# A change to a kernel

A Trainium2 kernel in Tile. Each change is traced through the code before it is run; then its result is given, and at the end why.

## The inputs

From the reference program:

~~~python
kernel_name = 'mk_decoder_postln_d1_seqx_r4_c090d8'
~~~

The reference program's inputs, by name, type and shape:

~~~text
x: float32 [4, 512, 512]
ctx_2048: float32 [4, 64, 512]
L0_attn_Wq: float32 [512, 512]
L0_attn_Wk: float32 [512, 512]
L0_attn_Wv: float32 [512, 512]
L0_attn_Wo: float32 [512, 512]
L0_xattn_ln_w: float32 [512]
L0_xattn_ln_b: float32 [512]
L0_xattn_wq: float32 [2048, 512]
L0_xattn_wq_scale: float32 []
L0_xattn_q_in_scale: float32 [512]
L0_xattn_wqx: float32 [2048, 512]
L0_xattn_wqx_scale: float32 []
L0_xattn_qx_in_scale: float32 [512]
L0_xattn_wk: float32 [1024, 512]
L0_xattn_wk_scale: float32 []
L0_xattn_k_in_scale: float32 [512]
L0_xattn_wv: float32 [1024, 512]
L0_xattn_wv_scale: float32 []
L0_xattn_v_in_scale: float32 [512]
L0_xattn_w_kv_x: float32 [2048, 512]
L0_xattn_qln_w: float32 [128]
L0_xattn_qln_b: float32 [128]
L0_xattn_kln_w: float32 [128]
L0_xattn_kln_b: float32 [128]
L0_xattn_qxln_w: float32 [128]
L0_xattn_qxln_b: float32 [128]
L0_xattn_kxln_w: float32 [128]
L0_xattn_kxln_b: float32 [128]
L0_xattn_wproj: float32 [512, 4096]
L0_xattn_proj_w_scale: float32 []
L0_xattn_proj_in_scale: float32 []
L0_xattn_proj_smooth: float32 [4096]
L0_ffn_w_gate_up: float32 [4096, 512]
L0_ffn_w_down: float32 [512, 2048]
~~~

## The kernel

This version passes the check below. Parts that the changes do not touch are left out, as marked.

~~~python
import math
from contextlib import ExitStack
import concourse.bass as bass
import concourse.tile as tile
from concourse import mybir
from concourse._compat import with_exitstack
from concourse.masks import make_identity
F32 = mybir.dt.float32
BF16 = mybir.dt.bfloat16
I32 = mybir.dt.int32
U16 = mybir.dt.uint16
F32R = mybir.dt.float32r
AF = mybir.ActivationFunctionType
ALU = mybir.AluOpType
AX = mybir.AxisListType
PSUM = bass.MemoryType.PSUM
P = 128
B, S, C = 4, 512, 512
SC = 64
NT = B * S // P
TPB = S // P
KC = C // P
G, HPG, D = 8, 2, 128
NH = G * HPG
F = 2048
FC = F // P
EPS = 1e-5
RND = 1.5 * 2.0**23
LN_W, LN_B = 0, 4
IN_SCALE = 8
SMOOTH = 24
QLN_W, QLN_B, QXLN_W, QXLN_B, KLN_W, KLN_B, KXLN_W, KXLN_B = range(56, 64)
NPAR = 64
WQ_S, WQX_S, WK_S, WV_S, PW_S, PIN_S = range(6)
# ... lines 35 to 53 left out
):
    nc = tc.nc
    sm_scale = 1.0 / math.sqrt(D)
    GP = G // 2
    nc.scalar.preload_act_table_set("natural_log_exp_and_others")
    def pool_in(stack, name, bufs, **kw):
        return stack.enter_context(tc.tile_pool(name=name, bufs=bufs, **kw))
    L, R = dict(side="left", reuse_waits="tile"), dict(side="right", reuse_waits="tile")
# ... lines 62 to 65 left out
    ident = const.tile([P, P], F32, name="ident")
    make_identity(nc, ident)
    nhalf = const.tile([P, 8], F32, name="nhalf")
    nc.vector.memset(nhalf, -0.5)
    x1d = [keep.tile([P, C], F32, name=f"x1d{t}", tag=f"x1d{t}") for t in range(NT)]
    x2d = [keep.tile([P, C], F32, name=f"x2d{t}", tag=f"x2d{t}") for t in range(NT)]
    def load_x(b, src, queue=nc.gpsimd, pool=xres):
        xb = [pool.tile([P, C], F32, name="x", tag="x") for _ in range(TPB)]
        for i in range(TPB):
            queue.dma_start(xb[i], src(b * TPB + i))
        return xb
    def rstd_of(var, scale=1.0):
        n = var.shape[1]
        y = small.tile([P, n], F32, name="rstd", tag=f"rstd{n}")
        nc.gpsimd.tensor_scalar(y, var, scale, EPS, ALU.mult, ALU.add)
        nc.gpsimd.tensor_tensor(y, y, nhalf[:, :n], ALU.pow)
        return y
    def transpose4(dst, src, idn):
        for c in range(4):
            nc.tensor.transpose(dst[:, c, :], src[:, c * P : (c + 1) * P], idn)
    par_t = const.tile([P, NPAR], F32, name="par_t")
    scal_t = const.tile([P, 6], F32, name="scal_t")
    inv_t = const.tile([P, SMOOTH + 2 * NH - IN_SCALE], F32, name="inv_t")
    psc_t = const.tile([P, 1], F32, name="psc_t")
    lsc_t = const.tile([P, 16], F32, name="lsc_t")
    qp_t = const.tile([P, 4], F32, name="qp_t")
    mag_t = const.tile([P, 48], F32, name="mag_t")
    tsc_t = const.tile([P, 2], F32, name="tsc_t")
    tinv_t = const.tile([P, 2], F32, name="tinv_t")
    rest_t = const.tile([P, 4 * G], F32, name="rest_t")
    flag_t = const.tile([P, 1], I32, name="flag_t")
    nrnd = const.tile([P, 1], F32, name="nrnd")
    nc.vector.memset(nrnd, -RND)
    ones = const.tile([P, P], F32, name="ones")
    nc.vector.memset(ones, 1.0)
    ident_h = const.tile([P, P], BF16, name="ident_h")
    nc.vector.tensor_copy(ident_h, ident)
    fqp = hat = lnp = quants = ps_mm = ps_t = ps_s = None
    def open_inputs(stack, right):
        nonlocal fqp, lnp, quants
        fqp = pool_in(stack, "fqp", 1)
        lnp = pool_in(stack, "lnp", 4)
        quants = pool_in(right, "quants", 4, **R)
# ... lines 109 to 111 left out
    class Later:
        def __init__(self):
            self.todo, self.slot = [], 0
        def add(self, ready, due, cost, f):
            at = sum(1 for e in self.todo if e[0] <= self.slot + due)
            self.todo.insert(at, (self.slot + due, self.slot + ready, cost, f))
        def run(self, room):
            for e in list(self.todo):
                due, ready, cost, f = e
                if ready <= self.slot and (room > 0 or due <= self.slot):
                    self.todo.remove(e)
                    room -= cost
                    f()
    later = Later()
    early = []
    def run_early():
        while early:
            early.pop(0)()
    def ln_statistics(t, i, st6, mv):
        nc.vector.bn_stats(st6[:, i, :], t)
        nc.vector.bn_aggr(mv[:, i, :], st6[:, i, :])
    def ln_tiles():
        return [small.tile([P, TPB, k], F32, name=f"x_ln{k}", tag=f"x_ln{k}", bufs=3) for k in (6, 2)]
    def ln_apply(mv, src, dst, then, due=3):
        y = rstd_of(mv[:, :, 1])
        def apply(t):
            nc.vector.tensor_scalar(
                dst[t], src[t], mv[:, t, 0:1], y[:, t : t + 1], ALU.subtract, ALU.mult
            )
            then(t)
        for t in range(TPB):
            later.add(1, due, 0.6, lambda t=t: apply(t))
    def round_later(y, dst, due):
        n = y.shape[1]
        add, ms = later.add, []
        def exponent():
            ms.append(fqp.tile([P, n], BF16, name="fq_m", bufs=2))
            nc.vector.tensor_scalar(
                ms[0].bitcast(U16), y.bitcast(U16), 0x7F80, None, ALU.bitwise_and)
# ... lines 151 to 157 left out
    class Inputs:
        def __init__(self, b, xb=None, then=lambda t: None):
            xb = xb or load_x(b, lambda t: x1d[t], nc.sync)
            xbs[b] = xb
            self.qa = qas[b] = {}
            self.lns = [None] * KC
            self.xh = xh = [hat.tile([P, C], F32, name="xh", tag="hat") for _ in range(TPB)]
            ln = ln_tiles()
            for i in range(TPB):
                later.add(1, 2, 0.9, lambda i=i: ln_statistics(xb[i], i, *ln))
            later.add(1, 2, 0.0, lambda: ln_apply(ln[1], xb, xh, then))
        def turn(self, c):
            pt = ps_t.tile([P, 4, P], F32, name="pt", tag="pt")
            for i in range(TPB):
                nc.tensor.transpose(pt[:, i, :], self.xh[i][:, c * P : (c + 1) * P], ident)
            def copy():
                ln = self.lns[c] = lnp.tile([P, S], F32, name="lnT")
                nc.scalar.activation(
                    ln, pt.rearrange("p i s -> p (i s)"), AF.Identity,
                    scale=par_t[:, LN_W + c : LN_W + c + 1], bias=par_t[:, LN_B + c : LN_B + c + 1],
                )
            early.append(copy)
        def quantise(self, w, c0, due=1):
            def begin():
                if c0 == 0:
                    self.qa[w] = quants.tile([P, KC, S], F32R, name="qa", tag="qa")
                y = fqp.tile([P, 2 * S], BF16, name="fq_y", bufs=4)
                for j in range(2):
                    col = 4 * w + c0 + j
                    nc.scalar.activation(
                        y[:, j * S : (j + 1) * S], self.lns[c0 + j], AF.Copy,
                        scale=inv_t[:, col : col + 1],
                    )
                round_later(y, self.qa[w][:, c0 : c0 + 2, :].rearrange("p c s -> p (c s)"), due)
            early.append(begin)
    wl_d = {
        (gp, w, c): keep.tile([P, 2, C], F32, name="wl_d", tag=f"wl{gp}_{w}_{c}")
        for gp in range(GP) for w in range(3) for c in range(KC)
    }
    wb_d = [keep.tile([P, 8, C], BF16, name="wb_d", tag=f"wb{gp}") for gp in range(GP)]
    kx_d = {(pr, g): keep.tile([P, P], F32, name="kx_d", tag=f"kx{pr}_{g}") for pr in range(2) for g in range(G)}
    vx_d = {(pr, g): keep.tile([P, D], F32, name="vx_d", tag=f"vx{pr}_{g}") for pr in range(2) for g in range(G)}
# ... lines 200 to 208 left out
    w_q, w_k, w_vT, w_o = (wA.tile([P, KC, C], F32, name=n, tag=n) for n in ("wq1", "wk1", "wvT", "wo1"))
    nc.gpsimd.dma_start(par_t, par)
    nc.gpsimd.dma_start(scal_t, scal.broadcast_to([P, 6]))
    def derive_params():
        nc.vector.reciprocal(inv_t, par_t[:, IN_SCALE : SMOOTH + 2 * NH])
        nc.vector.tensor_tensor(
            psc_t, scal_t[:, PIN_S : PIN_S + 1], scal_t[:, PW_S : PW_S + 1], ALU.mult
        )
        for w in range(4):
            nc.vector.tensor_scalar(
                lsc_t[:, 4 * w : 4 * w + 4], par_t[:, IN_SCALE + 4 * w : IN_SCALE + 4 * w + 4],
                scal_t[:, w : w + 1], None, ALU.mult,
            )
        nc.vector.tensor_scalar(qp_t, par_t[:, QLN_W : QXLN_B + 1], sm_scale, None, ALU.mult)
    def act(name):
        return actA.tile([P, 4, C], F32, name=name, tag="act")
    def product(lhs, rhs, n=C):
        ps = psA.tile([P, C], F32, name="psA_", tag="psA")
        for c in range(4):
            nc.tensor.matmul(ps[:, :n], lhsT=lhs(c), rhs=rhs(c), start=(c == 0), stop=(c == 3))
        return ps[:, :n]
    class Feature:
        def __init__(self, b):
            self.b = b
            self.xb = load_x(b, lambda t: x[t * P : (t + 1) * P, :], nc.sync, xA if b == 2 else xres)
        def gram(self):
            self.g = act("gram")
            for r in range(KC):
                yield lambda: product(
                    lambda i: self.xb[i][:, r * P : (r + 1) * P], lambda i: self.xb[i][:, r * P :],
                    C - r * P,
                ), lambda ps: nc.scalar.copy(self.g[:, r, r * P :], ps)
        def gram_by_rows(self):
            self.g = act("gram")
            def products():
                ps = [psA.tile([P, C], F32, name="psA_", tag="psA") for _ in range(KC)]
                for i in range(TPB):
                    for r in range(KC):
                        nc.tensor.matmul(
                            ps[r][:, : C - r * P], lhsT=self.xb[i][:, r * P : (r + 1) * P],
                            rhs=self.xb[i][:, r * P :], start=(i == 0), stop=(i == TPB - 1),
                        )
                return ps
            def copies(ps):
                for r in range(KC):
                    nc.scalar.copy(self.g[:, r, r * P :], ps[r][:, : C - r * P])
            yield products, copies
        def mirror(self, r, at_once=False):
            pt = ps_t.tile([P, 4, P], F32, name="ptA", tag="pt")
            for c in range(r):
                nc.tensor.transpose(pt[:, c, :], self.g[:, c, r * P : (r + 1) * P], ident)
            def copy():
                nc.vector.tensor_copy(
                    self.g[:, r, : r * P], pt[:, :r, :].rearrange("p c s -> p (c s)")
                )
            if at_once:
                copy()
            else:
                early.append(copy)
        def turn(self, i):
            if i == 0:
                self.xT = act("xT")
            turn_rows(self.xb[i], self.xT, i)
        def chain(self, name, lhs, rhs):
            dst = act(name)
            setattr(self, name, dst)
            for f in range(KC)[:: -1 if name == "h" else 1]:
                yield lambda: product(
                    lambda e: lhs[:, e, f * P : (f + 1) * P], lambda e: rhs[:, e, :]
                ), lambda ps: nc.scalar.copy(dst[:, f, :], ps)
        def scores(self):
            self.a = act("a1")
            def softmax(e, ps):
                nm = small.tile([P, 1], F32, name="nm")
                rs = small.tile([P, 1], F32, name="rsum")
                a = self.a[:, e, :]
                nc.vector.tensor_reduce(nm, ps, AX.X, ALU.max)
                nc.vector.tensor_scalar(nm, nm, -0.25, None, ALU.mult)
                nc.scalar.activation(a, ps, AF.Exp, bias=nm, scale=0.25, accum_out=rs)
                def quotients():
                    nc.vector.reciprocal(rs, rs)
                    nc.gpsimd.tensor_scalar(a, a, rs, 1.0, ALU.mult, ALU.mult)
                early.append(quotients)
# ... lines 292 to 295 left out
        def output(self):
            ln, due = ln_tiles(), 2 if self.b + 1 < B else 26
            def add(i, ps):
                nc.vector.tensor_tensor(self.xb[i], ps, self.xb[i], ALU.add)
                later.add(0, due, 0.9, lambda: ln_statistics(self.xb[i], i, *ln))
                if i == TPB - 1:
                    later.add(0, due, 0.0, lambda: ln_apply(ln[1], self.xb, self.xb, store, due + 1))
            def store(i):
                nc.sync.dma_start(x1d[self.b * TPB + i], self.xb[i])
                if i == TPB - 1 and self.b == 0:
                    later.add(0, 1, 0.0, first_inputs)
            for i in range(TPB):
# ... lines 308 to 310 left out
    def turn_rows(src, dst, i):
        pt = ps_t.tile([P, 4, P], F32, name="ptA", tag="pt")
        transpose4(pt, src, ident)
        early.append(lambda: nc.vector.tensor_copy(dst[:, :, i * P : (i + 1) * P], pt))
    def first_inputs():
        done = []
        def then(t):
            done.append(t)
            if len(done) == TPB:
                steps.extend(lambda c=c: new.turn(c) for c in range(KC))
                for w in (2, 3, 0, 1):
                    for c in (0, 2):
                        steps.extend((lambda w=w, c=c: new.quantise(w, c), lambda: None))
        new = Inputs(0, fa[0].xb, then)
    def prepare_linear(gp, w, c):
        gs = slice(2 * gp, 2 * gp + 2)
        r = prep.tile([P, 4, D], F32, name="wr", bufs=WR)
        if w < 2:
            src = wqkv[gs, :, c, QX0 * w : QX0 * w + 256].rearrange("g p n -> p g n")
            nc.sync.dma_start(r.rearrange("p (g h) d -> p g (h d)", g=2), src)
        else:
            for j in range(2):
                src = wqkv[gs, :, c, K0 + j * D : K0 + (j + 1) * D]
                nc.sync.dma_start(r[:, 2 * j : 2 * j + 2, :], src.rearrange("g p n -> p g n"))
        m = 4 if w < 2 else 2
        def center():
            mean = small.tile([P, m], F32, name="w_mean", tag=f"w_mean{m}")
            nc.vector.tensor_reduce(mean, r[:, :m, :], AX.X, ALU.add)
            nc.vector.scalar_tensor_tensor(
                r[:, :m, :], mean.unsqueeze(2).broadcast_to([P, m, D]), -1.0 / D, r[:, :m, :],
                ALU.mult, ALU.add,
            )
            early.append(first)
        def parts():
            for j, n, k in ((0, 4, w),) if w < 2 else ((0, 2, 2), (2, 2, 3)):
                yield (
                    slice(j * D, (j + n) * D), r[:, j : j + n, :].rearrange("p h d -> p (h d)"),
                    lsc_t[:, 4 * k + c : 4 * k + c + 1],
                )
        def first():
            d = prep.tile([P, 2, C], F32R, name="wd", bufs=3)
            for cols, src, scale in parts():
                nc.scalar.activation(d[:, 0, cols], src, AF.Copy, scale=scale)
            later.add(0, 3, 0.7, lambda: second(d))
        def second(d):
            for cols, src, scale in parts():
                nc.vector.scalar_tensor_tensor(
                    d[:, 1, cols], src, scale, d[:, 0, cols].bitcast(F32), ALU.mult, ALU.subtract
                )
            nc.sync.dma_start(wl_d[gp, w, c], d.bitcast(F32))
            finished()
        later.add(LAG, LAG + 4, 1.3, center)
    def prepare_proj(g, j):
        r = prep.tile([P, C], F32, name="wr", bufs=WR)
        nc.sync.dma_start(r, wproj[g, :, j, :])
        def convert():
            d = prep.tile([P, C], BF16, name="wb")
            nc.scalar.copy(d, r)
            nc.sync.dma_start(wb_d[g // 2][:, 4 * (g % 2) + j, :], d)
            nc.gpsimd.tensor_tensor(r, r, d, ALU.subtract)
            later.add(1, 2, 0.0, rest)
        def rest():
            nc.scalar.activation(r, r, AF.Abs, accum_out=rest_t[:, 4 * g + j : 4 * g + j + 1])
            finished()
        later.add(LAG, LAG + 2, 0.0, convert)
    def ternary_mean(w, n, j, i, at):
        r = prep.tile([P, C], F32, name="wr", bufs=WR)
        nc.sync.dma_start(r, w[j, :, i * C : (i + 1) * C])
        def add_up():
            nc.scalar.activation(r, r, AF.Abs, accum_out=mag_t[:, at : at + 1])
            finished()
        later.add(LAG, LAG + 2, 0.0, add_up)
    LAG, WR = 4, 10
    under_way = [0]
    def finished():
        under_way[0] -= 1
    wkv = []
    def load_context(g):
        wkv.append(prep.tile([P, KC, 2 * D], F32, name="wkv"))
        nc.gpsimd.dma_start(wkv[-1], wkvx[g])
    def context(*gs):
        def products(g):
            w = wkv.pop(0)
            pss = [psA.tile([P, C], F32, name="psA_", tag="psA") for _ in range(2)]
            for pr, ps in enumerate(pss):
                for c in range(KC):
                    nc.tensor.matmul(
                        ps[:, : 2 * D], lhsT=ctT[pr][:, c, :], rhs=w[:, c, :],
                        start=(c == 0), stop=(c == KC - 1),
                    )
            if g + 2 < G:
                load_context(g + 2)
            return pss
        def copies(g, pss):
            for pr, ps in enumerate(pss):
                st6 = small.tile([P, 6], F32, name="kx_st")
                mv = small.tile([P, 2], F32, name="kx_mv")
                nc.vector.bn_stats(st6, ps[:, :D])
                nc.vector.bn_aggr(mv, st6)
                kv = prep.tile([P, 2, D], F32, name="kv", bufs=4)
                nc.vector.tensor_copy(kv[:, 1, :], ps[:, D : 2 * D])
                nc.sync.dma_start(vx_d[pr, g], kv[:, 1, :])
                later.add(1, 1, 0.4, lambda pr=pr, ps=ps, mv=mv, kv=kv, y=rstd_of(mv[:, 1:2]): normalise(
                    pr, g, ps, mv, kv, y))
        def normalise(pr, g, ps, mv, kv, y):
            nc.vector.tensor_scalar(kv[:, 0, :], ps[:, :D], mv[:, 0:1], y, ALU.subtract, ALU.mult)
            turned.append((pr, g, kv))
# ... lines 418 to 420 left out
    def turn_context():
        pt = ps_t.tile([P, 4, P], F32, name="ptA", tag="pt")
        todo = turned[:]
        turned.clear()
        for j, (pr, g, kv) in enumerate(todo):
            nc.tensor.transpose(pt[:, j, :], kv[:, 0, :], ident)
        def copy():
            kT = prep.tile([P, 4, P], F32, name="kxT", bufs=1)
            n = len(todo)
            nc.scalar.activation(
                kT[:, :n, :], pt[:, :n, :], AF.Identity,
                scale=par_t[:, KXLN_W : KXLN_W + 1], bias=par_t[:, KXLN_B : KXLN_B + 1],
            )
            for j, (pr, g, kv) in enumerate(todo):
                nc.sync.dma_start(kx_d[pr, g], kT[:, j, :])
        early.append(copy)
    linear_jobs = [
        lambda gp=gp, w=w, c=c: prepare_linear(gp, w, c)
        for gp in range(GP) for w in (2, 0, 1) for c in range(KC)
    ]
    proj_jobs = [lambda g=g, j=j: prepare_proj(g, j) for g in range(G) for j in range(4)]
    side_jobs = [(linear_jobs, proj_jobs)[k % 5 % 2].pop(0) for k in range(len(linear_jobs + proj_jobs))]
    sums = [lambda j=j, i=i: ternary_mean(wgu, 8, j, i, 4 * j + i) for j in range(8) for i in range(4)]
    sums += [lambda j=j, i=i: ternary_mean(wdn, 4, j, i, 32 + 4 * j + i) for j in range(4) for i in range(4)]
    steps = []
    def begin(jobs):
        if jobs:
            under_way[0] += 1
            jobs.pop(0)()
    def run(part, extra=(), own=0.0):
        extra = list(extra)
        for multiply, take in part:
            run_early()
            ps = multiply()
            later.run(3.0 - own - 0.6 * bool(extra))
            if later.slot > 3 and own < 1.0:
                begin(side_jobs)
                if later.slot % 2:
                    begin(sums)
            if extra:
                extra.pop(0)()
            elif steps and own < 0.85:
                steps.pop(0)()
            take(ps)
            later.slot += 1
    in_order = ctx.enter_context(ExitStack())
    in_order.enter_context(tc.manual_schedule(engines={mybir.EngineType.PE}))
# ... lines 468 to 478 left out
    for pr in range(2):
        t = prep.tile([P, KC, 2, SC], F32, name="cT", tag=f"cT{pr}", bufs=1)
# ... lines 481 to 492 left out
    for b in range(B):
        me, nxt = fa[b], fa[b + 1] if b + 1 < B else None
        if nxt:
            run(nxt.gram(), 3 * nothing + [turn_context])
        else:
            run(context(6, 7), (), 1.5)
        if b + 2 < B:
            fa.append(Feature(b + 2))
        run(me.chain("m", me.a, w_o), each(nxt.mirror, (1, 2, 3)) if nxt else ())
        run(me.chain("z", w_vT, me.m), each(me.turn, range(4)) if nxt else [turn_context])
        if nxt:
            run(nxt.chain("h", nxt.g, w_k))
        run(me.output(), (), 0.8)
        if nxt:
            run(nxt.scores(), () if b + 2 < B else each(nxt.turn, range(4)), 0.9)
            if b < 2:
                run(context(2 * b + 2, 2 * b + 3), (), 1.5)
    while under_way[0] or side_jobs or sums or early or steps:
        run_early()
        later.run(3.0)
        begin(side_jobs)
        begin(sums)
        if steps:
            steps.pop(0)()
        later.slot += 1
    in_slots.close()
    tots = []
    def totals():
        for of in (mag_t[:, :32], mag_t[:, 32:], rest_t):
            tots.append(small.tile([P, 1], F32, name="t_tot"))
            nc.vector.tensor_reduce(tots[-1], of, AX.X, ALU.add)
    def totals_of_all():
        pm = ps_mm.tile([P, C], F32, name="pm", tag="mm")
        for j, tot in enumerate(tots):
            nc.tensor.matmul(pm[:, j : j + 1], lhsT=ones, rhs=tot, start=True, stop=True)
        for j, count in enumerate((2 * F * C, F * C)):
            nc.vector.tensor_scalar(tsc_t[:, j : j + 1], pm[:, j : j + 1], 1.0 / count, EPS, ALU.mult, ALU.max)
        nc.vector.reciprocal(tinv_t, tsc_t)
        nc.vector.tensor_scalar(flag_t, pm[:, 2:3], 0.0, None, ALU.not_equal)
# ... lines 532 to 536 left out
    def open_attention(stack, right, wl, v, p, pt, cq, wp, raw):
# ... lines 538 to 545 left out
        wpp = pool_in(stack, "wpp", wp, **L)
        hat = pool_in(stack, "hat", 8 if raw else 4, **L)
        hatk = pool_in(stack, "hatk", 4, **L) if raw else hat
        if raw:
            raws = pool_in(stack, "raws", 1, **L)
# ... lines 551 to 558 left out
    def statistics():
        while fresh:
            unit, w, i, ps = fresh.pop(0)
            n = 2 if w == 2 else 4
            stt = small.tile([P, n, 3], F32, name="qk_st", tag=f"qk_st{n}")
            for j in range(n // 2):
                nc.vector.bn_stats(
                    stt[:, 2 * j : 2 * j + 2, :].rearrange("p a b -> p (a b)"),
                    ps[:, 2 * j * D : (2 * j + 2) * D].rearrange("p (h d) -> p d h", h=2),
                )
            unscaled.append((unit, w, n, ps, rstd_of(stt[:, :, 2], 1.0 / D)))
    def scale(but=0):
        while len(unscaled) > but:
            unit, w, n, ps, y = unscaled.pop(0)
            xn = (hat if n == 4 else hatk).tile([P, n, D], F32, name="xn", tag="hat")
            nc.vector.tensor_tensor(
                xn, ps[:, : n * D].rearrange("p (h d) -> p h d", h=n),
                y.unsqueeze(2).broadcast_to([P, n, D]), ALU.mult,
            )
            unit.xn[w].append(xn)
    def flush():
        statistics()
        scale()
        while early or later.todo:
            run_early()
            later.run(0)
            later.slot += 1
    def head_inv(col):
        at = SMOOTH - IN_SCALE + col
        return inv_t[:, at : at + 1]
    class Unit:
        def __init__(self, u):
            self.b, self.gp = divmod(u, GP)
            self.xn = {0: [], 1: [], 2: []}
            self.qT, self.qxT, self.kT = [], [], []
            self.cq = {}
            self.half = {}
            self.pT = None
            self.kx, self.vx = {}, {}
        def load_linear(self, w):
            ws = [wts.tile([P, 2, C], F32R, name="wl", tag="wl") for _ in range(KC)]
            for c in range(KC):
                nc.sync.dma_start(ws[c].bitcast(F32), wl_d[self.gp, w, c])
            return ws
        def linear(self, w, i):
            if i == 0:
# ... lines 605 to 609 left out
            ps = ps_mm.tile([P, C], F32, name="pl", tag="mm")
            for a, at, n in ((2, 0, 256), (3, 256, 256)) if w == 2 else ((w, 0, C),):
                for c in range(KC):
                    for k in range(2):
                        nc.tensor.matmul(
                            ps[:, at : at + n], lhsT=self.qa[a][:, c, ts],
                            rhs=self.ws[c][:, k, at : at + n],
                            start=(c == 0 and k == 0), stop=(c == KC - 1 and k == 1),
                        )
            fresh.append((self, w, i, ps))
            if w == 2:
                self.val.append(vals.tile([P, 2 * D], F32, name="val"))
                nc.scalar.copy(self.val[i], ps[:, 2 * D :])
        def turn(self, w, j):
            dst, (name, n) = (self.qT, self.qxT, self.kT)[w], turned_as[w]
            if w == 2:
                sc, bi = par_t[:, KLN_W : KLN_W + 1], par_t[:, KLN_B : KLN_B + 1]
            else:
                sc, bi = qp_t[:, 2 * w : 2 * w + 1], qp_t[:, 2 * w + 1 : 2 * w + 2]
            pt = ps_t.tile([P, 4, P], F32, name="pt", tag="pt")
            for i in range(TPB):
                nc.tensor.transpose(pt[:, i, :], self.xn[w][i][:, j, :], ident)
            def copy():
                t = qkp.tile([P, S], F32, name=name, tag=name, bufs=n)
                nc.scalar.activation(
                    t, pt.rearrange("p i s -> p (i s)"), AF.Identity, scale=sc, bias=bi
                )
                dst.append(t)
            early.append(copy)
        def score(self, h, i):
            self.ps = ps_s.tile([P, S], F32, name="ps", tag="pt")
            nc.tensor.matmul(
                self.ps, lhsT=self.qT[h][:, i * P : (i + 1) * P], rhs=self.kT[h // 2],
                start=True, stop=True,
            )
            self.nm = small.tile([P, 1], F32, name="nm")
            nc.vector.tensor_reduce(self.nm, self.ps, AX.X, ALU.max, negate=True)
        def exponents(self):
            self.p = prob.tile([P, S], F32, name="p", tag="p")
            self.rs = small.tile([P, 1], F32, name="rsum")
            nc.scalar.activation(self.p, self.ps, AF.Exp, bias=self.nm, accum_out=self.rs)
        def quotients(self):
            nc.vector.reciprocal(self.rs, self.rs)
            nc.gpsimd.tensor_scalar(self.p, self.p, self.rs, 1.0, ALU.mult, ALU.mult)
        def part(self):
            p2 = planes.tile([P, 2, S], U16, name="p2", bufs=1)
            nc.gpsimd.tensor_copy(p2, self.p.bitcast(U16).rearrange("p (k h) -> p h k", h=2))
            return p2
        def send(self, p2):
            t2 = planes.tile([P, 2 * TPB, P], U16, name="t2", bufs=2)
            nc.sync.dma_start(t2, p2.rearrange("p h k -> p (h k)"), transpose=True)
            return t2
        def receive(self, i, t2):
            self.open_turned()
            nc.scalar.copy(
                self.pT[:, :, i * P : (i + 1) * P].bitcast(U16).rearrange("p c (q h) -> p c q h", h=2),
                t2.rearrange("p (h c) q -> p c q h", h=2),
            )
        def open_turned(self):
            if self.pT is None:
                self.pT = probT.tile([P, TPB, S], F32, name="pT")
        def turn_score(self, i, p):
            self.open_turned()
            pt = ps_t.tile([P, 4, P], F32, name="pt", tag="pt")
            transpose4(pt, p, ident)
            nc.scalar.copy(self.pT[:, :, i * P : (i + 1) * P], pt)
        def value(self, h):
            po = ps_mm.tile([P, S], F32, name="po", tag="mm")
            j = h // 2
            for c in range(TPB):
                nc.tensor.matmul(
                    po, lhsT=self.val[c][:, j * D : (j + 1) * D], rhs=self.pT[:, c, :],
                    start=(c == 0), stop=(c == TPB - 1),
                )
            self.pT = None
            early.append(lambda: self.finish(0, j, h % 2, po))
        def finish(self, half, j, h, po):
            if h == 0:
                self.half[half] = fqp.tile([P, 2 * S], BF16, name="fq_y", bufs=4)
            y = self.half[half]
            inv = head_inv(half * NH + (2 * self.gp + j) * HPG + h)
            nc.scalar.activation(y[:, h * S : (h + 1) * S], po, AF.Copy, scale=inv)
            if h == 1:
                q = catq.tile([P, 2, S], BF16 if parts == 1 else F32R, name="cq")
                round_later(y, q.rearrange("p h s -> p (h s)"), 1)
                self.cq[j, half] = q
        def load_context(self, j):
            g = 2 * self.gp + j
            pr, bh = self.b // 2, (self.b % 2) * SC
            self.kx[j] = cross.tile([P, SC], F32, name="kxT")
            nc.sync.dma_start(self.kx[j], kx_d[pr, g][:, bh : bh + SC])
            self.vx[j] = cross.tile([P, D], F32, name="vx")
            for h in range(HPG):
                nc.sync.dma_start(self.vx[j][h * SC : (h + 1) * SC, :], vx_d[pr, g][bh : bh + SC, :])
        def context_scores(self, j):
            ps = ps_mm.tile([P, S], F32, name="psx", tag="mm")
            for h in range(HPG):
                nc.tensor.matmul(
                    ps[h * SC : (h + 1) * SC, :], lhsT=self.kx[j], rhs=self.qxT[2 * j + h],
                    start=True, stop=True,
                )
            def copy():
                self.sx = cross.tile([P, S], F32, name="sx", tag="pxT", bufs=1)
                nc.scalar.copy(self.sx, ps)
            early.append(copy)
        def context_softmax(self):
            ps = ps_s.tile([P, TPB, P], F32, name="psr", tag="pt")
            transpose4(ps, self.sx, ident)
            mx = small.tile([P, TPB * HPG], F32, name="mx")
            rs = small.tile([P, TPB * HPG], F32, name="rsx")
            ps3 = ps.rearrange("p i (h t) -> p (i h) t", h=HPG)
            wide = lambda t: t.unsqueeze(2).broadcast_to([P, TPB * HPG, SC])
            def exponents():
                p3 = self.p3 = prob.tile([P, TPB * HPG, SC], F32, name="p3", tag="p3", bufs=1)
                nc.vector.tensor_tensor(p3, ps3, wide(mx), ALU.subtract)
                nc.scalar.activation(p3, p3, AF.Exp)
            def quotients():
                nc.vector.reciprocal(rs, rs)
                nc.gpsimd.tensor_tensor(self.p3, self.p3, wide(rs), ALU.mult)
            later.add(1, 1, 0.7, lambda: nc.vector.tensor_reduce(mx, ps3, AX.X, ALU.max))
            later.add(1, 1, 0.7, exponents)
            later.add(2, 2, 0.7, lambda: nc.vector.tensor_reduce(rs, self.p3, AX.X, ALU.add))
            later.add(2, 2, 0.2, quotients)
        def context_turn(self):
            pt = ps_t.tile([P, 4, P], F32, name="pt", tag="pt")
            transpose4(pt, self.p3.rearrange("p a t -> p (a t)"), ident)
            def copy():
                self.pxT = cross.tile([P, S], F32, name="pxT", tag="pxT", bufs=1)
                nc.scalar.copy(self.pxT, pt.rearrange("p i s -> p (i s)"))
            early.append(copy)
        def context_values(self, j):
            for h in range(HPG):
                po = ps_mm.tile([P, S], F32, name="po", tag="mm")
                hs = slice(h * SC, (h + 1) * SC)
                nc.tensor.matmul(po, lhsT=self.vx[j][hs, :], rhs=self.pxT[hs, :], start=True, stop=True)
                early.append(lambda h=h, po=po: self.finish(1, j, h, po))
        def load_out(self, pairs=()):
            if parts == 1:
                wb = wpp.tile([P, 8, C], BF16, name="wb", tag="wp")
                nc.sync.dma_start(wb, wb_d[self.gp])
                self.wp = [(wb[:, k, :],) for k in range(8)]
                return
            self.wp = [None] * 8
            for k in (4 * j + 2 * half + h for j, half in pairs for h in range(HPG)):
                r = wpp.tile([P, C], F32, name="wr", tag="wr", bufs=1)
                nc.sync.dma_start(r, wproj[2 * self.gp + k // 4, :, k % 4, :])
                w = wpp.tile([P, 2, C], F32R, name="wp", tag="wp")
                nc.scalar.copy(w[:, 0, :], r)
                nc.vector.tensor_tensor(w[:, 1, :], r, w[:, 0, :].bitcast(F32), ALU.subtract)
                self.wp[k] = w[:, 0, :], w[:, 1, :]
        def out(self, i, pairs, first=True, last=True):
            if first:
                self.pp[i] = ps_mm.tile([P, C], F32, name="pp", tag="mm")
            pp = self.pp[i]
            terms = [
                (self.cq[j, half][:, h, i * P : (i + 1) * P], w)
                for j, half in pairs for h in range(HPG) for w in self.wp[4 * j + 2 * half + h]
            ]
            for n, (q, w) in enumerate(terms):
                nc.tensor.matmul(
                    pp, lhsT=q, rhs=w, start=(first and n == 0), stop=(last and n == len(terms) - 1)
                )
            if not last:
                return
            done = self.gp == GP - 1 and pairs[-1] == (1, 0)
            xb = xbs[self.b]
            if i == 0 and done:
                self.ln = ln_tiles()
            def add():
                nc.vector.scalar_tensor_tensor(xb[i], pp, psc_t, xb[i], ALU.mult, ALU.add)
                if done:
                    later.add(0, 2, 0.9, lambda: ln_statistics(xb[i], i, *self.ln))
                if done and i == TPB - 1:
                    later.add(0, 2, 0.0, lambda: ln_apply(self.ln[1], xb, xb, store))
            def store(t):
                nc.sync.dma_start(x2d[self.b * TPB + t], xb[t])
            later.add(1, 1, 0.8, add)
    PAIRS = (0, 0), (0, 1), (1, 1), (1, 0)
    gu, dn = [], []
    ternary = [(wgu, j, 0) for j in range(8)] + [(wdn, j, 1) for j in range(4)]
    tern_d = [keep.tile([P, 4 * C], BF16, name="tern_d", tag=f"tern{k}") for k in range(12)]
    def prepare_ternary(k, part):
        src, j, mean = ternary[k]
        cols = slice(part * C, (part + 1) * C)
        r = raws.tile([P, C], F32, name="raw")
        nc.sync.dma_start(r, src[j][:, cols])
        def last():
            nc.vector.tensor_scalar(r, r, -1.0, RND, ALU.max, ALU.add)
            early.append(finish)
        def finish():
            t = raws.tile([P, C], BF16, name="tern")
            nc.scalar.activation(t, r, AF.Identity, bias=nrnd)
            nc.sync.dma_start(tern_d[k][:, cols], t)
        later.add(1, 2, 0.3, lambda: nc.vector.tensor_scalar(
            r, r, tinv_t[:, mean : mean + 1], 1.0, ALU.mult, ALU.min))
        later.add(2, 3, 0.3, last)
    NU = B * GP
    xbs[0] = load_x(0, lambda t: x1d[t], nc.sync)
    units = {0: Unit(0)}
    inputs_of = {}
    in_slots = ExitStack()
    in_slots.enter_context(tc.manual_schedule(engines={
        mybir.EngineType.DVE, mybir.EngineType.Activation, mybir.EngineType.Pool}))
    def warm(*pieces):
        run_early()
        for f, *a in pieces:
            f(*a)
        statistics()
        scale(1)
        later.run(0)
        later.slot += 1
    me = units[0]
    for i in range(TPB):
        warm((me.linear, 2, i))
    for i in range(TPB):
        warm((me.linear, 1, i), *[[(totals,)], [(totals_of_all,)], [], []][i])
    for i, (w, j) in enumerate(((2, 0), (2, 1), (1, 0), (1, 1))):
        warm((me.linear, 0, i), (me.turn, w, j))
    units[1] = Unit(1)
    warm((me.turn, 1, 2), (units[1].linear, 2, 0))
    warm((me.turn, 1, 3))
    warm((me.turn, 0, 0))
    def plan(u):
        me, last, nxt = units[u], units.get(u - 1), units.get(u + 1)
        pl = {s: [] for s in range(16)}
        def add(s, f, *a):
            pl[s].append(lambda: f(*a))
        if nxt:
            for s, w, i in LINEARS[u == 0 :]:
                add(s, nxt.linear, w, i)
        if u == 0:
            for j in range(1, 4):
                add(j, me.turn, 0, j)
        else:
            add(0, me.turn, 0, 3)
            for j in range(4):
                add(1 + j, me.turn, 1, j)
        if nxt:
            for s, w, j in TURNS:
                add(s, nxt.turn, w, j)
        for j, (l, a, r, t, v) in enumerate(CONTEXT):
            add(l, me.load_context, j)
            add(a, me.context_scores, j)
            add(r, me.context_softmax)
            add(t, me.context_turn)
            add(v + (not nxt), me.context_values, j)
        if last:
            if nxt:
                add(1, last.load_out)
            last.pp = {}
            for i, s in enumerate(OUT if nxt else (5, 9)):
                add(s, last.out, i, PAIRS)
        if not (me.gp == GP - 2 and me.b + 1 < B) and len(prepared) < 12:
            for part in range(4):
                add(4 * part, prepare_ternary, len(prepared), part)
            prepared.append(u)
        b = me.b + 1
        if me.gp == GP - 2 and b < B:
            add(0, lambda: inputs_of.update({b: Inputs(b)}))
            for c in range(KC):
                add(5 + c, lambda c=c: inputs_of[b].turn(c))
            quants_at = ((6, 2, 0, 3), (8, 2, 2, 3), (10, 3, 0, 3), (12, 3, 2, 2), (14, 0, 0, 5))
        elif me.gp == GP - 1 and b < B:
            quants_at = ((2, 0, 2, 3), (4, 1, 0, 3), (7, 1, 2, 3))
        else:
            quants_at = ()
        for s, *how in quants_at:
            add(s, lambda how=how: inputs_of[b].quantise(*how))
        return pl
    prepared = []
    LINEARS = (
        (0, 2, 0), (1, 2, 1), (2, 2, 2), (4, 2, 3), (5, 0, 0), (6, 0, 1), (8, 0, 2), (9, 0, 3),
        (10, 1, 0), (12, 1, 1), (13, 1, 2), (14, 1, 3),
    )
    TURNS = (10, 2, 0), (12, 2, 1), (13, 0, 0), (14, 0, 1), (15, 0, 2)
    CONTEXT = (1, 4, 5, 9, 10), (6, 8, 9, 13, 14)
    OUT = 6, 8, 9, 12
    BY_DMA = (0, 1)
    scored = []
    parted = []
    on_way = []
    heads = []
    for u in range(NU):
        if 0 < u < NU - 1:
            units[u + 1] = Unit(u + 1)
        me = units[u]
        pl = plan(u)
        for s in range(16):
            h, i = divmod(s, TPB)
            run_early()
            me.score(h, i)
            scale()
            if parted:
                m, k, p2 = parted.pop()
                on_way.append((m, k, m.send(p2)))
            at = 3 if u < NU - 1 else 2
            if i == at and heads:
                me.exponents()
                m, k = heads.pop(0)
                m.value(k)
            if scored and scored[0][0] == later.slot - 2:
                m, *k = scored.pop(0)[1:]
                m.turn_score(*k)
            if i != at or u + h == 0:
                me.exponents()
            if i not in BY_DMA or u == NU - 1:
                scored.append((later.slot, me, i, me.p))
            if i == TPB - 1:
                heads.append((me, h))
            for f in pl[s]:
                f()
            later.run(0.9)
            me.quotients()
            if i in BY_DMA and u < NU - 1:
                parted.append((me, i, me.part()))
            statistics()
            later.run(0.9)
            if on_way and i in (0, 1) and (u or h or i == 3):
                m, *a = on_way.pop(0)
                m.receive(*a)
            later.slot += 1
            if u == NU - 1 and s == 0:
                right.close()
                right = ctx.enter_context(ExitStack())
                wf = pool_in(ctx, "wf", 1, **R)
                units[u - 1].load_out()
                wpp = pool_in(right, "wpp_end", 1, **R)
                catq_end = pool_in(right, "catq_end", 4, **R)
                me.load_out()
                for k in range(12):
                    t = wf.tile([P, 4 * C], BF16, name=f"tern_{k}", tag=f"tern_{k}")
                    nc.sync.dma_start(t, tern_d[k])
                    (gu if k < 8 else dn).append(t)
            if u == NU - 1 and s == 3:
                catq = catq_end
    me, last = units[NU - 1], units[NU - 2]
    me.pp = {}
    run_early()
    for m, *a in on_way:
        m.receive(*a)
    for n, (_, m, *k) in enumerate(scored):
        m.turn_score(*k)
        last.out(2 + n, PAIRS)
    later.run(9)
    me.value(3)
    later.slot += 1
    run_early()
    later.run(0)
    for i in range(3):
        me.out(i, PAIRS[:3], True, False)
    later.slot += 1
    for _ in range(3):
        run_early()
        later.run(9)
        later.slot += 1
    for i in range(TPB):
        if i == 3:
            me.out(i, PAIRS)
        else:
            me.out(i, PAIRS[3:], False, True)
    flush()
    in_slots.close()
    right.close()
    st.close()
    inputs.close()
    def feed_forward():
        with ExitStack() as st:
            pool = lambda name, bufs, **kw: st.enter_context(tc.tile_pool(name=name, bufs=bufs, **kw))
            act = pool("act", 3, reuse_waits="tile")
            ps_h = pool("ps_h", 5, space=PSUM)
            ps_f = pool("ps_f", 1, space=PSUM)
            ps_d = pool("ps_d", 2, space=PSUM)
            def largest(src, name):
                sc = small.tile([P, 1], F32, name=name)
                nc.vector.tensor_reduce(sc, src, AX.X, ALU.max, apply_absolute_value=True)
                return sc
            def factors(sc, name, w_scale):
                inv = small.tile([P, 1], F32, name=f"{name}_inv")
                ds = small.tile([P, 1], F32, name=f"{name}_ds")
                nc.vector.tensor_scalar(sc, sc, EPS, 1.0 / 127.0, ALU.max, ALU.mult)
                nc.vector.reciprocal(inv, sc)
                nc.vector.tensor_tensor(ds, sc, w_scale, ALU.mult)
                return inv, ds
            def integers(dst, tmp, src, inv, engine=nc.gpsimd):
                engine.tensor_scalar(tmp, src, inv, RND, ALU.mult, ALU.add)
                engine.tensor_scalar(dst, tmp, 1.0, -RND, ALU.mult, ALU.add)
            class Token:
                def __init__(self, t):
                    self.t = t
                    self.x = xres.tile([P, C], F32, name="x", tag="x")
                    nc.sync.dma_start(self.x, x2d[t])
                def scale_in(self):
                    self.inv, self.ds = factors(largest(self.x, "xi_sc"), "xi", tsc_t[:, 0:1])
                def round_in(self):
                    self.xi = act.tile([P, C], BF16, name="xi_i")
                    integers(self.xi, act.tile([P, C], F32, name="xi_r"), self.x, self.inv)
                def turn_in(self):
                    self.xiT = act.tile([P, KC, P], BF16, name="xiT")
                    if self.t > 0:
                        nc.sync.dma_start(self.xiT, self.xi, transpose=True)
                        return
                    pt = ps_f.tile([P, 4, P], BF16, name="ptf")
                    transpose4(pt, self.xi, ident_h)
                    nc.scalar.copy(self.xiT, pt)
                def up(self, j):
                    if j == 0:
                        self.h = act.tile([P, F], F32, name="h")
                    pg = ps_h.tile([P, C], F32, name="pg", tag="ph")
                    pu = ps_h.tile([P, C], F32, name="pu", tag="ph")
                    for ps, w in ((pg, gu[2 * j]), (pu, gu[2 * j + 1])):
                        for c in range(KC):
                            nc.tensor.matmul(
                                ps, lhsT=self.xiT[:, c, :], rhs=w[:, c * C : (c + 1) * C],
                                start=(c == 0), stop=(c == KC - 1),
                            )
                    hj = self.h[:, j * C : (j + 1) * C]
                    nc.scalar.activation(hj, pg, AF.Silu, scale=self.ds)
                    nc.vector.scalar_tensor_tensor(hj, pu, self.ds, hj, ALU.mult, ALU.mult)
                def largest_mid(self, k):
                    sc = largest(self.h[:, 2 * k * C : 2 * (k + 1) * C], f"hi_sc{k}")
                    if k == 0:
                        self.sc = sc
                    else:
                        nc.vector.tensor_tensor(sc, sc, self.sc, ALU.max)
                        self.inv2, self.ds2 = factors(sc, "hi", tsc_t[:, 1:2])
                def round_mid(self, k):
                    if k == 0:
                        self.hi, self.hiT = act.tile([P, F], BF16, name="hi_i"), []
                    cs = slice(2 * k * C, 2 * (k + 1) * C)
                    integers(
                        self.hi[:, cs], self.h[:, cs], self.h[:, cs], self.inv2,
                        nc.vector if self.t == NT - 1 and k else nc.gpsimd,
                    )
                def turn_mid(self, k):
                    ht = act.tile([P, 8, P], BF16, name="hiT", bufs=4)
                    nc.sync.dma_start(ht, self.hi[:, 2 * k * C : 2 * (k + 1) * C], transpose=True)
                    self.hiT.append(ht)
                def down(self):
                    self.pd = ps_d.tile([P, C], F32, name="pd", tag="pd")
                    for f in range(FC):
                        nc.tensor.matmul(
                            self.pd, lhsT=self.hiT[f // 8][:, f % 8, :],
                            rhs=dn[f // 4][:, (f % 4) * C : (f % 4 + 1) * C],
                            start=(f == 0), stop=(f == FC - 1),
                        )
                def add(self):
                    nc.vector.scalar_tensor_tensor(self.x, self.pd, self.ds2, self.x, ALU.mult, ALU.add)
                    st6 = small.tile([P, 6], F32, name="y_st")
                    self.mv = small.tile([P, 2], F32, name="y_mv")
                    nc.vector.bn_stats(st6, self.x)
                    nc.vector.bn_aggr(self.mv, st6)
                    self.y = rstd_of(self.mv[:, 1:2])
                def finish(self):
                    nc.vector.tensor_scalar(
                        self.x, self.x, self.mv[:, 0:1], self.y, ALU.subtract, ALU.mult
                    )
                    nc.sync.dma_start(out[self.t * P : (self.t + 1) * P, :], self.x)
            toks = {t: Token(t) for t in range(4)}
            for t in range(2):
                toks[t].scale_in()
                toks[t].round_in()
                toks[t].turn_in()
            for t in range(NT + 3):
                me, later = toks.get(t), toks.get(t + 2)
                last, back, done = toks.get(t - 1), toks.get(t - 2), toks.get(t - 3)
                if t + 4 < NT:
                    toks[t + 4] = Token(t + 4)
                if done:
                    done.add()
                if last and t <= NT:
                    last.round_mid(1)
                    last.turn_mid(1)
                for j in range(4):
                    if me:
                        me.up(j)
                    if j == 0 and later:
                        later.scale_in()
                        later.round_in()
                        later.turn_in()
                    if j == 1 and me:
                        me.largest_mid(0)
                    if j == 2 and done:
                        done.finish()
                if back:
# ... lines 1094 to 1103 left out
    with tc.If(rest > 0):
# ... lines 1105 to 1109 left out
        for b in range(B):
# ... lines 1111 to 1115 left out
            for w in range(4):
                for c in (0, 2):
                    new.quantise(w, c)
                    flush()
            for gp in range(GP):
                me = Unit(b * GP + gp)
                me.pp = {}
                for w in (2, 0, 1):
                    for i in range(TPB):
                        me.linear(w, i)
                        flush()
                    for j in range(2 if w == 2 else 4):
                        me.turn(w, j)
                        flush()
# ... lines 1130 to 1154 left out
def _layout(i):
    import numpy as np
    def a(name):
        return np.asarray(i[name])
    def xa(name):
        return a("L0_xattn_" + name)
    def cols(v):
        return v.reshape(-1, P).T
    def heads(w, n):
        return w.reshape(G, n, KC, P).transpose(0, 3, 2, 1)
    cx = a("ctx_2048").reshape(2, 2, SC, KC, P).transpose(0, 4, 3, 1, 2)
    kvx = xa("w_kv_x").reshape(2, G * D, C)
# ... lines 1167 to 1199 left out
    }
    return {k: np.ascontiguousarray(v) for k, v in arrays.items()}
def kernel(**inputs):
    import concourse.bacc as _bacc
# ... lines 1204 to 1206 left out
    args = [
        nc.dram_tensor(name, v.shape, mybir.dt.from_np(v.dtype), kind="ExternalInput").ap()
        for name, v in arrays.items()
    ]
    args.append(nc.dram_tensor("out_0_dram", (B * S, C), F32, kind="ExternalOutput").ap())
    with tile.TileContext(nc) as tc:
        decoder_layer(tc, *args)
    r = _run(nc, [arrays], core_ids=[0])
    return r.results[0]["out_0_dram"].reshape(B, S, C)
~~~

## The check

Each version is built for the chip and then run in the instruction-level simulator with its race detector on. The run must end, and the outputs must be finite and agree with the reference within bounds. A version can fail by a data race, a semaphore race, a deadlock, NaN or inf, wrong values, a read of memory that it has not written, or a refusal by the build. The simulator fills memory that was never written with NaN and refuses most reads of bytes that still belong to an earlier tile. Tile gives a tile its slot at its first write; tiles of one tag take their slots in the order in which the code first writes them, while other ready work may be reordered; a deadlock over slots is found when the kernel is built.

## Change 1, to the kernel above

~~~diff
--- before.py
+++ after.py
@@ -884,7 +884,12 @@
     TURNS = (10, 2, 0), (12, 2, 1), (13, 0, 0), (14, 0, 1), (15, 0, 2)
     CONTEXT = (1, 4, 5, 9, 10), (6, 8, 9, 13, 14)
     OUT = 6, 8, 9, 12
-    BY_DMA = (0, 1)
+    def halved(u):
+        return u % GP >= 2 and u < NU - GP
+    def by_dma(u):
+        if u == NU - 1:
+            return ()
+        return (0,) if halved(u) else (0, 1)
     scored = []
     parted = []
     on_way = []
@@ -901,8 +906,8 @@
             scale()
             if parted:
                 m, k, p2 = parted.pop()
-                on_way.append((m, k, m.send(p2)))
-            at = 3 if u < NU - 1 else 2
+                on_way.append((later.slot, m, k, m.send(p2)))
+            at = 2 if u == NU - 1 or halved(u) else 3
             if i == at and heads:
                 me.exponents()
                 m, k = heads.pop(0)
@@ -912,7 +917,7 @@
                 m.turn_score(*k)
             if i != at or u + h == 0:
                 me.exponents()
-            if i not in BY_DMA or u == NU - 1:
+            if i not in by_dma(u):
                 scored.append((later.slot, me, i, me.p))
             if i == TPB - 1:
                 heads.append((me, h))
@@ -920,12 +925,12 @@
                 f()
             later.run(0.9)
             me.quotients()
-            if i in BY_DMA and u < NU - 1:
+            if i in by_dma(u):
                 parted.append((me, i, me.part()))
             statistics()
             later.run(0.9)
-            if on_way and i in (0, 1) and (u or h or i == 3):
-                m, *a = on_way.pop(0)
+            if on_way and on_way[0][0] <= later.slot - 3:
+                _, m, *a = on_way.pop(0)
                 m.receive(*a)
             later.slot += 1
             if u == NU - 1 and s == 0:
@@ -945,7 +950,7 @@
     me, last = units[NU - 1], units[NU - 2]
     me.pp = {}
     run_early()
-    for m, *a in on_way:
+    for _, m, *a in on_way:
         m.receive(*a)
     for n, (_, m, *k) in enumerate(scored):
         m.turn_score(*k)
~~~

### Trace

1. The hunks, in order.
 - Hunk 1 replaces the tuple `BY_DMA` by `halved(u)` and `by_dma(u)`. With GP = 4 and NU = 16, `halved` holds for u = 2, 3, 6, 7, 10, 11.
 - Hunk 2 adds the sending slot to each `on_way` entry. It also makes `at` 2 on halved units, which moves `value` (tag "mm", `pT`).
 - Hunk 3 sends chunk 1 of halved units through `turn_score` (tag "pt", `prob`).
 - Hunk 4 makes `part` (`p2`) follow `by_dma`, and `receive` now goes by age: `on_way[0][0] <= later.slot - 3`.
 - Hunk 5 unpacks the longer tuple at the end.

2. Tuple shapes. The append gives `(later.slot, m, k, m.send(p2))`. The pop `_, m, *a` gives `a = [k, t2]`, which matches `receive(self, i, t2)`. The final loop unpacks the same way. No printed line still names `BY_DMA`; lines 1130 to 1154 are left out.

3. Ordinary unit, first trips (u = 0, h = 0).
 - Slot 0: `part` of chunk 0. Slot 1: send, entry (1, ...), then `part` of chunk 1. Slot 2: send, entry (2, ...).
 - Slot 3: 1 <= 0 is false. Slot 4: 1 <= 1, so chunk 0 is received. Slot 5: the next head's chunk 0 is sent, then 2 <= 2 takes chunk 1.
 - Chunks 2 and 3 are scored at slots 2 and 3 and turned at 4 and 5. `value(0)` comes at slot 7.
 - The old test received at i = 0 and 1 of the next head, which is also 4 and 5. The removed guard on u, h and i loses nothing.

4. Halved unit, middle trip (u = 2, head 1, slots 4 to 7). Could two heads share one `pT`, since `self.pT` is one attribute?
 - Chunk 0: part 4, sent 5, received 8. Chunk 1: scored 5, turned 7. Chunk 2: turned 8. Chunk 3: turned 9.
 - `value(0)` runs at slot 6 and sets `self.pT = None`. Head 1 opens its tile at slot 7.
 - `value(1)` runs at slot 10, after 7, 8, 8 and 9; head 2 opens at slot 11. All four column blocks are written before each read. An `at` of 3 would have met `turn_score` one step after `value`, but 2 leaves a full slot.

5. Transitions.
 - u = 1 to 2: the last head was sent at 13 and 14 and is received at slots 0 and 1 of u = 2. Its chunks 2 and 3 are turned at 0 and 1, and `value(3)` comes at slot 2. Unit 2 opens its own `pT` at slot 3.
 - u = 3 to 4: chunk 0 was sent at 13 and is received at slot 0. Chunk 1 was turned at slot 15, chunks 2 and 3 at 0 and 1. `value(3)` is at slot 3 and unit 4 opens at slot 4.
 - u = 14 to 15: receipts at 0 and 1, `value` at slot 2, and in that slot `turn_score` of chunk 0 follows it. `by_dma(15)` is empty, so no `part` is made.
 - `scored` gains at most one entry a slot, so the equality with `later.slot - 2` never skips one.

6. Is `exponents` called exactly once a slot? On halved units at i = 2, `heads` holds the previous head, appended at i = 3, so the first branch runs and `i != at` is false. After u = 1 slot 15 the list is [h3], and slot 2 pops it. After u = 3 slot 15 it is [h3], popped at slot 3 of u = 4. For u + h = 0 the second branch runs alone. One call each.

7. The `p` tiles. Could the turn of chunk 1 need another `prob` buffer? At slot 3, i differs from `at`, so `turn_score(p1)` comes before `exponents` writes p3. At slot 2 the early `exponents` writes p2 while p1 is live, and p0 is finished after `part` in slot 0. In code order, unit 15 asks for p0, p1 and p2 at its slot 2, a larger demand than any here. The normalised p1 is written by the Pool `quotients` in slot 1, and Tile orders the PE read after it.

8. `p2` and `t2`. `p2` has one buffer, sent a slot after it is filled. On halved units one `t2` is in use; elsewhere slot 5 has the entries of slots 2 and 5, within `bufs=2`. Transposes stay on the SP queue, so no second transpose stream appears (the Trainium skill's DMA page warns of two).

9. PSUM tag "mm". `value` moves from the free slots 3, 7, 11, 15 onto 2, 6, 10, 14, where `LINEARS` also works. Can PE block for ever?
 - Slot 10 in PE order: value `po`, `pl`, then two context `po`, with slot 9's `pp` still waiting for its DVE `add`.
 - The `pl` of slot 9 is freed by `scale()`, emitted before `value`. The `pp` is freed by `later.run` in slot 10, whose DVE work needs nothing from the later PE work. The value `po` is freed by the first ACT job of slot 11's `run_early`, since its `finish` is appended before those of `pl[10]`.
 - So even three buffers would progress. The pool's count is in `open_attention`, left out. Slot 14 has the same pattern without a fresh `pp`.

10. PSUM tag "pt". The added `turn_score` at 3, 7, 11, 15 is copied by ACT in the same slot, and earlier deferred copies sit in `run_early` before it. Slot 4 already combined a turned score with `me.turn`, and slot 13 with two more turns. The context softmax tiles of slots 5 and 9 are read by DVE in slots 6 and 10, so none is held at 7 or 11.

11. `fq_y`, `bufs=4`. On u = 2, slot 15's `run_early` now opens three: head 2's value, the context one, and the quantise of pl[14].
 - Those of slots 13 (due 2) and perhaps 11 (due 3) may still be unread. Head 0/1's value and the first context one have due 1 from slot 11.
 - If the slot 11 one lives, ACT waits at the last of the three for a rounding op in slot 15's `later.run`. `Later` sorts by due, and DVE work before that needs score(15), whose PE work does not need the waiting ACT job. The context `finish` precedes the quantise in `early`.
 - `round_later` is partly left out, so its last reader cannot be confirmed; the printed order shows no cycle.

12. `catq`. In slot 11 the value `finish` now precedes the context `finish`, so cq[0,0] is taken before cq[0,1]. Both are keyed by `self.cq[j, half]`, and `out` picks by key. The previous unit's four are last read by `out` at slot 12; the earliest new one still starts in slot 11, as with the context one formerly. PE in slot 12 does not need that DVE write. cq[1,0] is complete well before `out` at slot 6.

13. Values. `turn_score` writes exact fp32 transposes into the same columns of `pT` that `receive` would have filled, so the sums keep their terms.

14. Weighing. The riskiest new access is the slot 3 `turn_score` write into `pT`. It is closed by coming after the previous head's `value` and its `self.pT = None`, which `at = 2` puts one slot earlier. What remains is a slot deadlock in the pools of steps 9, 11 and 12, and no printed line gives one. The forecast is that the version passes.

Verdict before the run: it passes the check (chance of passing: 85 in 100).

### Result

The version passed the check.

## Why change 1 passed

A near version read memory that it had not written, or went out of bounds:

~~~text
RuntimeError: Attempt to read data for sbuf tensor pT_6000 (id: 1208) accessed memory that's potentially conflicting with
  - pT_5789 (line 670, id: 1166)
~~~

From that version to this one:

~~~diff
--- before.py
+++ after.py
@@ -836,5 +836,5 @@
             pl[s].append(lambda: f(*a))
         if nxt:
-            for s, w, i in (LINEARS_2 if halved(u) else LINEARS)[u == 0 :]:
+            for s, w, i in LINEARS[u == 0 :]:
                 add(s, nxt.linear, w, i)
         if u == 0:
@@ -858,5 +858,5 @@
                 add(1, last.load_out)
             last.pp = {}
-            for i, s in enumerate((5, 7, 9, 11) if halved(u) else OUT if nxt else (5, 9)):
+            for i, s in enumerate(OUT if nxt else (5, 9)):
                 add(s, last.out, i, PAIRS)
         if not (me.gp == GP - 2 and me.b + 1 < B) and len(prepared) < 12:
@@ -882,13 +882,9 @@
         (10, 1, 0), (12, 1, 1), (13, 1, 2), (14, 1, 3),
     )
-    LINEARS_2 = (
-        (0, 2, 0), (1, 2, 1), (3, 2, 2), (5, 2, 3), (7, 0, 0), (8, 0, 1), (9, 0, 2), (11, 0, 3),
-        (12, 1, 0), (13, 1, 1), (13, 1, 2), (15, 1, 3),
-    )
     TURNS = (10, 2, 0), (12, 2, 1), (13, 0, 0), (14, 0, 1), (15, 0, 2)
     CONTEXT = (1, 4, 5, 9, 10), (6, 8, 9, 13, 14)
     OUT = 6, 8, 9, 12
     def halved(u):
-        return u % GP == 3 and u < NU - GP
+        return u % GP >= 2 and u < NU - GP
     def by_dma(u):
         if u == NU - 1:
@@ -911,5 +907,5 @@
             if parted:
                 m, k, p2 = parted.pop()
-                on_way.append((m, k, m.send(p2)))
+                on_way.append((later.slot, m, k, m.send(p2)))
             at = 2 if u == NU - 1 or halved(u) else 3
             if i == at and heads:
@@ -934,6 +930,6 @@
             statistics()
             later.run(0.9)
-            if on_way and i in (0,1) and (u or h or i == 3):
-                m, *a = on_way.pop(0)
+            if on_way and on_way[0][0] <= later.slot - 3:
+                _, m, *a = on_way.pop(0)
                 m.receive(*a)
             later.slot += 1
@@ -955,5 +951,5 @@
     me.pp = {}
     run_early()
-    for m, *a in on_way:
+    for _, m, *a in on_way:
         m.receive(*a)
     for n, (_, m, *k) in enumerate(scored):
~~~

Each unit has one `self.pT`; `value` reads it and sets it to `None`. A chunk must therefore be received after the previous head's `value` and before its own. This rule comes from the code. In a halved unit, head 1's chunk 0 is sent at slot 5, `value(0)` runs at slot 6 and `value(1)` at slot 10. `on_way[0][0] <= later.slot - 3` delays its receipt to slot 8, inside that window.

In a halved unit the near version received whenever `i in (0,1)` and `on_way` was not empty. With only chunk 0 sent by DMA, the slot 4 receipt emptied the list. The entry sent at slot 5 was then popped in slot 5, where `receive` wrote it into head 0's `pT`. At slots 9 and 13 the next head's chunk 0 went the same way into the tiles of heads 1 and 2, so it is head 3's tile, opened at slot 15 by `turn_score`, that never got columns 0 to 127, and `value(3)` read them at slot 3 of the next unit. Those bytes still belonged to an earlier `pT`, which fits "`pT_6000`" against "`pT_5789`". The message names the tiles but not the head; that it was head 3 comes from the code. The slot stored at `send` and the age test remove exactly this.

With two DMA chunks, the old test had always found the older entries first, at slots 4 and 5, so it held in the kernel before the change.

On a chip. No chip run of this version is shown, and a pass in the simulator leaves that open.

The trace in hindsight. The forecast was right. Step 4 decided it: sent at 5, received at 8, between `value(0)` at 6 and `value(1)` at 10. It checked the receipt times but did not say that the old `i in (0, 1)` test would have popped the entry at once.

Step 8 is false in "On halved units one `t2` is in use": in slot 1 of u = 2 the send joins the entry sent at slot 14 of u = 1, so two are in use, still within `bufs=2`.

Steps 9, 11 and 12 left slot deadlocks open, step 9 on an unseen pool count and step 11 on the partly left-out `round_later`; the passing build settles all three.

To carry over. When fewer chunks of a head travel through a delayed queue, recompute each pop against the `value` calls of the previous head and its own: a test on position in the head can pop an entry too early once the queue runs empty.
